# A change to a kernel

A Trainium2 kernel in raw Bass for eight cores. Each change is traced through the code before it is run; then its result is given, and at the end why.

## The inputs

From the reference program:

~~~python
kernel_name = 'mk_macaron_d1_jaxref_r4_b54d39'
_drawn_inputs = setup_inputs
def setup_inputs(seed: int=0):
    np.random.seed(seed)
    _w = jnp.asarray
    def _L0_attn_setup():
        import jax, jax.numpy as jnp
        import numpy as np
        D_MODEL = 256
        NUM_HEADS = 16
        D_K = D_MODEL // NUM_HEADS
        THETA = 10000.0
        NEG_INF = -1000000000.0
        def _rope(x, positions):
            half = D_K // 2
            inv_freq = 1.0 / THETA ** (jnp.arange(0, D_K, 2, dtype=jnp.float32) / D_K)
            angles = positions.astype(jnp.float32)[:, None] * inv_freq
            cos, sin = (jnp.cos(angles), jnp.sin(angles))
            xe = x[..., 0::2]
            xo = x[..., 1::2]
            re = xe * cos - xo * sin
            ro = xe * sin + xo * cos
            return jnp.stack([re, ro], axis=-1).reshape(x.shape).astype(x.dtype)
        key = jax.random.key(seed)
        ks = jax.random.split(key, 5)
        sigma = np.sqrt(2.0 / (D_MODEL + D_MODEL))
        x = jax.random.normal(ks[0], (2, 512, D_MODEL), dtype=jnp.float32)
        mk = lambda k: (sigma * jax.random.normal(k, (D_MODEL, D_MODEL))).astype(jnp.float32)
        return {'x': x, 'Wq': mk(ks[1]), 'bq': jnp.zeros((D_MODEL,), jnp.float32), 'Wk': mk(ks[2]), 'bk': jnp.zeros((D_MODEL,), jnp.float32), 'Wv': mk(ks[3]), 'bv': jnp.zeros((D_MODEL,), jnp.float32), 'Wo': mk(ks[4]), 'bo': jnp.zeros((D_MODEL,), jnp.float32), 'token_positions': jnp.arange(512, dtype=jnp.int64) if jax.config.jax_enable_x64 else jnp.arange(512, dtype=jnp.int32)}
    _L0_attn_in = _L0_attn_setup()
    def _L0_ffn_setup():
        import jax, jax.numpy as jnp
        import numpy as np
        TOP_K = 2
        key = jax.random.key(seed)
        k1, k2, k3 = jax.random.split(key, 3)
        B, S, H, E = (4, 512, 256, 8)
        hidden_states = jax.random.normal(k1, (B, S, H), dtype=jnp.float32)
        Wg = jax.random.normal(k2, (H, E), dtype=jnp.float32) * H ** (-0.5)
        We = jax.random.normal(k3, (E, H, H), dtype=jnp.float32) * H ** (-0.5)
        be = jnp.zeros((E, H), dtype=jnp.float32)
        return {'hidden_states': hidden_states, 'Wg': Wg, 'We': We, 'be': be}
    _L0_ffn_in = _L0_ffn_setup()
    _d = {'L0_attn_x': _L0_attn_in['x'], 'L0_attn_Wq': _L0_attn_in['Wq'], 'L0_attn_bq': _L0_attn_in['bq'], 'L0_attn_Wk': _L0_attn_in['Wk'], 'L0_attn_bk': _L0_attn_in['bk'], 'L0_attn_Wv': _L0_attn_in['Wv'], 'L0_attn_bv': _L0_attn_in['bv'], 'L0_attn_Wo': _L0_attn_in['Wo'], 'L0_attn_bo': _L0_attn_in['bo'], 'L0_attn_token_positions': _L0_attn_in['token_positions'], 'L0_ffn_Wg': _L0_ffn_in['Wg'], 'L0_ffn_We': _L0_ffn_in['We'], 'L0_ffn_be': _L0_ffn_in['be']}
    _x0 = _d['L0_attn_x']
    _d['L0_attn_x'] = jax.random.normal(jax.random.fold_in(jax.random.key(seed), 1), (16, 1024, 256), dtype=_x0.dtype)
    del _x0
    return _d
def setup_inputs(seed=0):
    import zlib
    import numpy as np
    out = dict(_drawn_inputs(seed))
    spreads = {'L0_attn_bq': (0.0, 0.314),
     'L0_attn_bk': (0.0, 0.393),
     'L0_attn_bv': (0.0, 0.1),
     'L0_attn_bo': (0.0, 0.1),
     'L0_ffn_be': (0.0, 0.1)}
    factors = {}
    for name, (base, spread) in spreads.items():
        noise = np.random.default_rng([zlib.crc32(name.encode()), seed]).standard_normal(out[name].shape)
        drawn = base * np.exp(spread * noise) if base else spread * noise
        out[name] = jnp.asarray(drawn.astype(out[name].dtype))
    for name, factor in factors.items():
        out[name] = (out[name] * factor).astype(out[name].dtype)
    return out
~~~

## The kernel

This version passes the check below. Parts that the changes do not touch are left out, as marked.

~~~python
from contextlib import ExitStack
import numpy as np
import concourse.bass as bass
from concourse import mybir
F32 = mybir.dt.float32
FR = mybir.dt.float32r
U32 = mybir.dt.uint32
ALU = mybir.AluOpType
ACT = mybir.ActivationFunctionType
P = 128
CORES = 8
BATCHES = 16
B, S, D = BATCHES // CORES, 1024, 256
H, DK, E = 16, 16, 8
KC = D // P
UNIT = 512
TILES = UNIT // P
UNITS = B * S // UNIT
HG = 4
GROUPS = H // HG
ALL_GROUPS = B * GROUPS
KT = S // P
MT = HG * KT
EPS = 1e-5
THETA = 10000.0
MASKED = -1e30
# ... lines 27 to 33 stand in the diff
    __getattr__ = dict.__getitem__
    __setattr__ = dict.__setitem__
class Chain:
    def __init__(self, eng, sem):
        self.eng, self.sem, self.k = eng, sem, 0
    def done(self, ins):
        ins.then_inc(self.sem, 1)
        self.k += 1
    def wait(self):
        self.eng.wait_ge(self.sem, self.k)
class Arena:
    def __init__(self, nc, start):
        self.nc, self.at = nc, start
    def take(self, name, shape, dt=F32):
        size = int(np.prod(shape[1:])) * 4
        tensor = self.nc.alloc_sbuf_tensor_at(name, shape, dt, offset=self.at)
        self.at += -(-size // 32) * 32
        return tensor
def rows(ap, unit):
    return ap[:, bass.ds(unit * TILES, TILES), :]
def exists(unit):
    return 0 <= unit < UNITS
LAG = 2
SLOTS = 4
BANKS = 4
HALF = MT // 2
QT = KT // 2
def max_items():
    halves = [[(j, qt, head) for qt in range(QT) for head in range(HG)] for j in range(2)]
# ... lines 63 to 68 stand in the diff
    return head, j * QT + qt
def max_column(item):
    j, qt, head = item
    return j * HALF + (head % 2 * PAIRS + head // 2) * QT + qt
def max_count(item):
    return [i for i in ITEMS if turned_half(i) is None].index(item) + 1
def turned_half(item):
    return {"turn0": 0, "turn1": 1}.get(item)
def chunks(item):
    return 1 if turned_half(item) is not None or tile_place(item)[1] < QT else 2
def max_ring():
    ring, pos = {}, 0
    for item in ITEMS:
        size = 1 if turned_half(item) is None and chunks(item) == 1 else 2
        ring[item] = (pos, size)
        pos += size
    assert all(p % size == 0 for p, size in ring.values())
    return ring, pos
def score_plan():
    return [(j, kt, max(0, kt - 4 * j) * P, kt >= 4 * j) for j in range(2) for kt in range(4 * j + 4)]
LAST = ("sswsmswosmmsssmswsssmwwsssssssssw"
        "ossswsswsssssswsswssssssswsssssssw")
def front_order(plan):
    done = len(ITEMS) - CARRY
    work = {"s": [("score", r, (h, h)) for r in range(len(plan)) for h in range(HG)],
            "w": [("weigh", (r - LAG) % len(plan), 0) for r in range(len(plan))],
            "o": [("sums", 1, 1), ("sums", 0, 0)],
# ... lines 96 to 109 stand in the diff
            due = (r * HG + place + 1) * len(pieces) // scores
            member = None
# ... lines 112 to 119 stand in the diff
            if place == 1:
                order.append(("weigh", (r - LAG) % len(plan), 0))
# ... lines 122 to 128 stand in the diff
N_STAGES = {"attend0": 0, "turn0": 0, "turn1": 6, "turn2": 7, "turn3": 9, "attend1": 10, "attend2": 13,
            "attend3": 16, "turn_a": 21, "a_hi": 25, "bias": 28, "proj": 32, "a_lo": 42, "rs": 49, "x2": 52,
            "norm": 66}
V_STAGES = {"turn": 7, "hi": 14, "lo": 15, "router": 16, "logits": 19, "gates": 28, "first0": 30, "top": 34,
            "logits_out": 41, "acc": 46, "gap": 48, "bias": 48, "gates_out": 50, "first1": 50}
N_START, V_START = (23, 75), (83,)
class Kernel:
    def __init__(self, nc, ctx, args):
        self.nc, self.ctx = nc, ctx
        (self.x, self.Wq, self.bq, self.Wk, self.bk, self.Wv, self.bv, self.Wo, self.bo,
         self.Wg, self.We, self.be, self.cos, self.sin, self.out) = args
        tiled = lambda ap: ap.rearrange("(n p) d -> p n d", p=P)
        scratch = lambda name, shape: nc.dram_tensor(name, shape, F32, kind="Internal").ap()
        self.x_v = tiled(self.x.rearrange("b s d -> (b s) d"))
        self.out_v = tiled(self.out.rearrange("b s d -> (b s) d"))
        self.x1_v, self.v_v = tiled(scratch("x1", (B * S, D))), tiled(scratch("v", (B * S, D)))
        self.qs = scratch("q_split", (B, 2, DK, 2, H, S // 2))
        self.ks = scratch("k_split", (B, 2, DK, H, S))
        self.os = scratch("o_sums", (B, GROUPS, HG, DK + 1, S))
        self.place()
        self.w, self.a, self.b, self.c = self.weights(), self.phase_a(), self.phase_b(), self.phase_c()
    def sem(self, name):
        return self.ctx.enter_context(self.nc.semaphore(name))
    def sems(self, tag, names):
        return State(**{n: self.sem(f"{n}_{tag}") for n in names.split()})
    def place(self):
        nc = self.nc
        m = self.mem = State()
        a = m.a = State()
        c = m.c = State()
        token_tiles = lambda arena, name: arena.take(name, [P, TILES, D])
        turned_parts = lambda arena, name: [arena.take(f"{name}{k}", [P, KC, UNIT], FR) for k in range(2)]
        square = lambda arena, name: [arena.take(f"{name}{k}", [P, KC, D], FR) for k in range(2)]
        keep = Arena(nc, -(-nc.sbuf_base // 32) * 32)
        m.ident = keep.take("ident", [P, P])
        m.We = [keep.take(f"We{k}", [P, KC, E * D], FR) for k in range(2)]
        m.Wg = [keep.take(f"Wg{k}", [P, KC, P], FR) for k in range(2)]
        m.be = keep.take("be", [P, TILES, D], FR)
        m.Wo = square(keep, "Wo")
        m.iota, m.nhalf = keep.take("iota", [P, E]), keep.take("nhalf", [P, TILES])
        m.iota_int = keep.take("iota_int", [P, E], mybir.dt.int32)
        m.bo, m.bv, m.bqk = keep.take("bo", [P, D]), keep.take("bv", [P, D]), keep.take("bqk", [P, 2, 2])
        m.lT = keep.take("lT", [P, P])
        m.m8, m.i8 = keep.take("m8", [P, TILES, 8]), keep.take("i8", [P, TILES, 8], U32)
# ... lines 173 to 185 left out
        m.Q, m.K = [], []
        def operands(arena):
            for _ in range(2):
                m.Q.append(arena.take(f"Qop{len(m.Q)}", [P, 2, PAIRS, S // 2], FR))
                m.K.append(arena.take(f"Kop{len(m.K)}", [P, PAIRS, S], FR))
        at, b, c0 = (Arena(nc, keep.at) for _ in range(3))
# ... lines 192 to 197 left out
        at, b = Arena(nc, b.at), Arena(nc, b.at)
# ... lines 199 to 203 left out
        at, b, c0 = Arena(nc, at.at), Arena(nc, at.at), Arena(nc, at.at)
# ... lines 205 to 216 left out
        at, b = Arena(nc, at.at), Arena(nc, at.at)
        a.odd.append(token_tiles(at, "odda1"))
        a.acc.append(token_tiles(at, "acca1"))
        m.V1 = [b.take(f"V1{g}", [P, KT, HG, 2 * DK]) for g in range(2)]
        assert at.at == b.at
        at, b = Arena(nc, at.at), Arena(nc, at.at)
# ... lines 223 to 232 left out
        m.W = [b.take(f"W{n}", [P, HG, 512]) for n in range(SLOTS)]
# ... lines 234 to 260 left out
    def sp_spread_bias(self, sp):
        m, w = self.mem, self.w
        sp.wait_ge(w.small_ready, 1)
        for i in range(TILES):
            for n, part in enumerate((0, 0, 1)):
                row = 32 * i + E * n
                sp.dma_start(m.be[row:row + E, i, :].bitcast(F32),
                             m.be_parts[part][:].bitcast(F32)).then_inc(w.bias_spread, 16)
    def pool_constants(self, pool):
# ... lines 270 to 272 left out
        pool.affine_select(out=m.ident[:], in_=m.ident[:], compare_op=ALU.not_equal, fill=1.0,
# ... lines 274 to 303 left out
    def dve_small(self, dve):
        m, w = self.mem, self.w
        own = Chain(dve, w.own)
        def split(hi, lo, src):
            own.done(dve.tensor_copy(hi, src))
            own.wait()
            own.done(dve.tensor_tensor(lo, src, hi.bitcast(F32), ALU.subtract))
# ... lines 311 to 315 left out
        own.wait()
        dve.drain().then_inc(w.small_ready, 1)
# ... lines 318 to 335 left out
    def dve_moments(self, dve, own, src, ln, i):
        own.done(dve.bn_stats(ln.st[:, i, :], src[:, i, :]))
    def dve_mv(self, dve, own, ln, n):
        own.wait()
        for i in range(TILES):
            own.done(dve.bn_aggr(ln.mv[:, i, :], ln.st[:, i, :]))
        own.wait()
        if n > 0:
            dve.wait_ge(ln.rs_ready, n)
        own.done(dve.tensor_scalar(ln.ve[:], ln.mv[:, :, 1], EPS, None, ALU.add))
        dve.tensor_scalar(ln.nm[:], ln.mv[:, :, 0], -1.0, None, ALU.mult).then_inc(ln.mv_ready, 1)
    def pool_rs(self, pool, ln, own, n):
# ... lines 348 to 350 left out
        own.done(pool.tensor_tensor(ln.rs[:], ln.ve[:], self.mem.nhalf[:], ALU.pow))
        own.wait()
# ... lines 353 to 367 left out
    def turn(self, pe, s, src, bank, pair, signal):
# ... lines 369 to 382 left out
    def pe_experts(self, pe, s, u, i, half):
        m = self.mem
        tile = u * TILES + i
        for c in (2 * half, 2 * half + 1):
            if tile == 0 and s is self.a:
# ... lines 388 to 392 left out
    def pe_turn_unit(self, pe, s, v):
        for pair in range(2):
# ... lines 395 to 397 left out
            self.turn(pe, s, s.ln.xn, pair, pair, s.turned)
# ... lines 399 to 426 left out
    def dve_router(self, dve, s, own, v):
# ... lines 428 to 430 left out
        for i in range(TILES):
            own.done(dve.max(m.m8[:, i, :], L[:, i, 0:E]))
        own.wait()
        for i in range(TILES):
            own.done(dve.max_index(m.i8[:, i, :], m.m8[:, i, :], L[:, i, 0:E]))
        dve.tensor_tensor(m.d[:], m.m8[:, :, 1], m.m8[:, :, 0], ALU.subtract).then_inc(s.gap_ready, 1)
        own.wait()
        own.done(dve.tensor_copy(m.top[:], m.i8[:, :, 0:2]))
        dve.wait_ge(s.e2_ready, v + 1)
        own.done(dve.tensor_scalar(m.den[:], m.e2[:], 2.0, 2.0, ALU.mult, ALU.add))
        own.wait()
        own.done(dve.reciprocal(m.g[:, :, 0], m.den[:]))
        own.wait()
        own.done(dve.tensor_tensor(m.g[:, :, 1], m.e2[:], m.g[:, :, 0], ALU.mult))
        wide = [P, TILES, 2, E]
        own.done(dve.tensor_tensor(m.hot[:], m.iota[:].unsqueeze(1).unsqueeze(1).to_broadcast(wide),
                                   m.top[:].unsqueeze(3).to_broadcast(wide), ALU.is_equal))
        own.wait()
        own.done(dve.tensor_tensor(m.G[:], m.hot[:], m.g[:].unsqueeze(3).to_broadcast(wide), ALU.mult))
        own.wait()
        gates = m.gates[v % 2]
        own.done(dve.tensor_tensor(gates[:], m.G[:, :, 0, :], m.G[:, :, 1, :], ALU.add))
        own.wait()
        own.done(dve.tensor_copy(m.Gh[:], gates[:]))
        own.wait()
        own.done(dve.tensor_copy(m.Gw[:, :, 0:E], m.Gh[:].bitcast(F32)))
        own.done(dve.tensor_copy(m.Gw[:, :, 2 * E:3 * E], m.Gh[:].bitcast(F32)))
# ... lines 458 to 484 left out
    def dve_combine(self, dve, s, own, u, i, half):
# ... lines 486 to 490 left out
        for c in (2 * half, 2 * half + 1):
            if c:
                own.wait()
            dve.wait_ge(s.experts, tile * 4 + c + 1)
            own.done(dve.scalar_tensor_tensor(out=acc, in0=s.psE[:, c, 0:D], scalar=gates[:, i, 2 * c:2 * c + 1],
# ... lines 496 to 499 left out
            else:
                dve.wait_ge(s.combined, tile * 4 + c)
                ins = dve.scalar_tensor_tensor(out=odd, in0=s.psE[:, c, D:2 * D], scalar=gate, in1=odd,
# ... lines 503 to 531 left out
        at = bass.ds(p % 2 * UNIT, UNIT)
# ... lines 533 to 561 left out
    def pe_tail(self, pe):
        m, s, w = self.mem, self.a, self.w
        def turn(p):
            for pair in range(2):
# ... lines 566 to 568 left out
                self.turn(pe, s, s.ln2.xn, 2 + pair, pair, s.turned2)
# ... lines 570 to 590 left out
        return {"turn": turn, "project_q": lambda p: project(p, 0), "project_k": lambda p: project(p, 1),
                "project_v": project_v}
    def pe_step_a(self, pe, u):
# ... lines 594 to 618 left out
        if exists(p):
            tail["turn"](p)
# ... lines 621 to 711 left out
    def rotate(self, eng, own, t, p, signal):
        m, s = self.mem, self.a
        at = slice(p % 2 * UNIT, (p % 2 + 1) * UNIT)
# ... lines 715 to 717 left out
        for e in range(2):
            own.done(eng.tensor_tensor(m.prod[t][0][:], m.raw[t][0][:], (m.cos, m.sin)[e][:, at], ALU.mult))
            own.done(eng.tensor_tensor(m.prod[t][1][:], m.raw[t][1][:], (m.sin, m.cos)[e][:, at], ALU.mult))
            own.wait()
# ... lines 722 to 757 left out
    def dve_tail(self, dve, own):
        m, s = self.mem, self.a
        def stats(p):
            for i in range(TILES):
                dve.wait_ge(s.summed, TILES * p + i + 1)
                self.dve_moments(dve, own, s.acc[p % 2], s.ln2, i)
            self.dve_mv(dve, own, s.ln2, p)
        def lo(p):
            for pair in range(2):
                dve.wait_ge(s.hi2, 2 * p + pair + 1)
                a = slice(pair * 2 * P, (pair + 1) * 2 * P)
                dve.tensor_tensor(m.x2T[1][:, :, a], self.turned_view(s, 2 + pair),
                                  m.x2T[0][:, :, a].bitcast(F32), ALU.subtract).then_inc(s.lo2, 1)
        return {"stats": stats, "lo": lo, "rotate_q": lambda p: self.rotate(dve, own, 0, p, s.rot_q),
                "lo_q": lambda p: self.split_lo(dve, 0, p)}
    def dve_step_a(self, dve, own, u):
        m, s, tail = self.mem, self.a, self.dve_tail(dve, own)
# ... lines 775 to 809 left out
        if exists(v):
            if v >= 2:
                dve.wait_ge(s.x1_stored[v % 2], 16 * (v // 2))
                dve.wait_ge(s.ln2.xn_ready, 2 * v - 2)
            self.dve_acc_set(dve, s, v)
        if exists(p):
            tail["lo_q"](p)
        if u == 0:
            for square in range(2, 4):
                self.dve_square(dve, square)
        if exists(u):
            self.dve_combine(dve, s, own, u, 3, 0)
            self.dve_combine(dve, s, own, u, 3, 1)
    def fill(self, tail, step):
        for place, item in enumerate(ITEMS[:FILL]):
            for stage, at in TAIL_AT.items():
                if at == place and stage in tail:
                    tail[stage](UNITS - 1)
            step(0, item)
    def phase_b(self):
        m = self.mem
        s = self.sems("b", "v_loaded v_spread setup own_p scores_m maxed nb_ready m_turned m_out scores exps kept "
                      "rows_used sums_out own_d")
        s.qk_loaded, s.rows_set = ([self.sem(f"{n}{g}") for g in range(BUFFERS)] for n in ("qk_loaded", "rows_set"))
        s.o_stored, s.m_loaded = ([self.sem(f"{name}{n}") for n in range(2)] for name in ("o_stored", "m_loaded"))
        s.plan = score_plan()
        s.R, s.diag = len(s.plan), sum(r[3] for r in s.plan)
        s.orders = [step_order(s.plan, g) for g in range(ALL_GROUPS)]
        s.ring, s.ring_length = max_ring()
        assert GROUPS * s.ring_length % BANKS == 0
        s.psM = m.ps[0][:].rearrange("p b n -> p (b n)")
        s.psS, s.psO = [m.ps[1][:, n, :] for n in range(3)], m.ps[1][:, 3, :]
        return s
    def columns(self, g, item, width):
        c = (self.b.ring_length * g + self.b.ring[item][0]) % BANKS * 512
        return slice(c, c + width)
    def last_user(self, item):
        s = self.b
        p = s.ring[item][0] + s.ring[item][1] - 1 - BANKS
        for back in range(2):
            for other, (q, size) in s.ring.items():
                if q <= p + back * s.ring_length < q + size:
                    return other, back
    def sp_load_qk(self, sp, g):
# ... lines 854 to 862 stand in the diff
            both_q, both_k = q.rearrange("t d j h n -> (t d) j h n"), k.rearrange("t d h n -> (t d) h n")
            for dst, src in ((m.Q[n][at:at + 2 * DK], both_q), (m.Q[n][at + 2 * DK:at + 3 * DK], q[0]),
                             (m.K[n][at:at + DK], k[0]), (m.K[n][at + DK:at + 3 * DK], both_k)):
                sp.dma_start(dst.bitcast(F32), src).then_inc(s.qk_loaded[n], 16)
    QK_LOADS = 16 * 8
    def sp_load_v(self, sp, b):
        sp.dma_start(self.mem.Vraw[:], self.v_v[:, bass.ds(b * KT, KT), :]).then_inc(self.b.v_loaded, 16)
    def sp_load_maxima(self, sp, g, j):
        m, s = self.mem, self.b
        sp.wait_ge(s.m_out, 2 * g + j + 1)
        for member in range(2):
            for part in range(2):
                at, of = member * PAIR + QK_ROWS + part, part * HALF + member * HALF // 2
                row = m.Q[g % BUFFERS][at:at + 1, j].bitcast(F32)
                sp.dma_start(row.rearrange("p h (t n) -> p (h t) n", n=P),
                             m.mT[j][of:of + HALF // 2, :].bitcast(F32)).then_inc(s.m_loaded[j], 16)
    M_LOADS = 16 * 4
    def sp_store_sums(self, sp, g):
        m, s = self.mem, self.b
        sp.wait_ge(s.sums_out, 2 * g + 2)
        for h in range(HG):
            sp.dma_start(self.os[g // GROUPS, g % GROUPS, h],
                         m.O[g % 2][32 * h:32 * h + DK + 1, :]).then_inc(s.o_stored[g % 2], 16)
    def sp_step_b(self, sp, g):
        s = self.b
        b, hg = divmod(g, GROUPS)
        self.sp_load_maxima(sp, g, 1)
        if g + 3 < ALL_GROUPS:
            self.sp_load_qk(sp, g + 3)
        if g > 0:
            self.sp_store_sums(sp, g - 1)
        if hg == 2 and b + 1 < B:
            sp.wait_ge(s.v_spread, g + 2)
            self.sp_load_v(sp, b + 1)
        if g + 1 < ALL_GROUPS:
            self.sp_load_maxima(sp, g + 1, 0)
    def pool_rows(self, pool, own, n):
        for at in (PAIR // 2, PAIR + PAIR // 2):
            own.done(pool.memset(self.mem.Q[n][at:at + PAIR // 2].bitcast(F32), 0.0))
# ... lines 902 to 907 stand in the diff
        own.wait()
        pool.affine_select(out=m.mask[:, S - P:S], in_=m.mask[:, S - P:S], compare_op=ALU.is_ge, fill=MASKED,
                           base=0, pattern=[[-1, P]], channel_multiplier=1).then_inc(s.setup, 1)
    def pool_spread_v(self, pool, g):
        m, s = self.mem, self.b
        b, hg = divmod(g, GROUPS)
        pool.wait_ge(s.v_loaded, 16 * b + 16)
        if g == 0:
            pool.wait_ge(self.a.consts, self.CONSTS)
        if g >= 2:
            pool.wait_ge(s.rows_used, s.R * (g - 1))
        for h in range(HG):
            c = (hg * HG + h) * DK
            ins = pool.tensor_tensor(m.V1[hg % 2][:, :, h, 0:DK], m.Vraw[:, :, c:c + DK],
                                     m.bv[:, c:c + DK].unsqueeze(1).to_broadcast([P, KT, DK]), ALU.add)
        ins.then_inc(s.v_spread, 1)
    def pool_group_1(self, pool, own):
        m, a = self.mem, self.a
        pool.wait_ge(a.summed, TILES * UNITS)
        pool.wait_ge(a.ln2.rs_ready, UNITS)
        pool.wait_ge(a.ln2.xn_ready, 2 * UNITS - 2)
        pool.wait_ge(a.x1_stored[0], 16 * UNITS // 2)
        self.pool_rows(pool, own, 2)
        self.pool_rows(pool, own, 3)
        pool.wait_ge(a.ln2.xn_ready, 2 * UNITS)
        pool.wait_ge(a.x1_stored[1], 16 * UNITS // 2)
        for g in range(2):
            own.done(pool.memset(m.V1[g][:], 1.0))
        own.wait()
    def pool_group_2(self, pool, own):
        a, s = self.a, self.b
        pool.wait_ge(a.v_ready, 2 * UNITS)
        pool.wait_ge(a.rot_q, 2 * UNITS)
        pool.wait_ge(a.rot_k, 2 * UNITS)
        pool.wait_ge(s.kept, s.diag // 2)
        self.pool_rows(pool, own, 4)
        self.pool_rows(pool, own, 5)
    def pool_step_b(self, pool, own, g, front):
        s = self.b
        for place, (kind, r, h) in enumerate(s.orders[g]):
            front(place)
            if kind == "score" and h[1] == HG - 1 and s.plan[r][3]:
                j, kt, c0, diag = s.plan[r]
                pool.wait_ge(s.exps, HG * (g * s.R + r + 1))
                W = self.mem.W[r % SLOTS][:, :, c0:c0 + P]
                pool.affine_select(out=W, in_=W, compare_op=ALU.is_ge, fill=0.0, base=0,
                                   pattern=[[0, HG], [1, P]], channel_multiplier=-1).then_inc(s.kept, 1)
                if r == 3 and g == 0:
# ... lines 956 to 967 stand in the diff
        dve.wait_ge(s.scores_m, g * MT + max_count(item))
        tile = s.psM[:, self.columns(g, item, w)]
        dve.tensor_tensor_reduce(tile, tile, m.mask[:, S - w:S], 1.0, LOWEST, ALU.add, ALU.max,
                                 m.mx[:, column:column + 1]).then_inc(s.maxed, 1)
    def dve_negate(self, dve, own, g, j):
        m, s = self.mem, self.b
        a = slice(j * HALF, (j + 1) * HALF)
        dve.wait_ge(s.maxed, g * MT + (j + 1) * HALF)
        if g > 0:
            dve.wait_ge(s.m_turned, 2 * g - 1 + j)
        own.done(dve.tensor_scalar(m.NB[:, j, 0], m.mx[:, a], -1.0, None, ALU.mult))
# ... lines 979 to 989 stand in the diff
        j = turned_half(item)
        if j is not None:
            act.wait_ge(s.m_turned, 2 * g + j + 1)
            if g > 0:
                act.wait_ge(s.m_loaded[j], self.M_LOADS * g)
            act.activation(m.mT[j][:], s.psM[0:2 * HALF, self.columns(g, item, P)], ACT.Copy).then_inc(s.m_out, 1)
    def act_take_sums(self, act, g, j):
        m, s = self.mem, self.b
        if g == 0 and j == 0:
            act.wait_ge(self.a.qk_stored, 128 * UNITS)
        act.wait_ge(s.rows_used, g * s.R + (4, s.R)[j])
        if j == 0 and g >= 2:
            act.wait_ge(s.o_stored[g % 2], 16 * HG * (g // 2))
        act.activation(m.O[g % 2][:, j * 512:(j + 1) * 512], s.psO, ACT.Copy).then_inc(s.sums_out, 1)
    def act_wait_slot(self, act, n):
        a = self.a
        for t in range(2):
            if n == 0:
                act.wait_ge((a.rot_q, a.rot_k)[t], 2 * UNITS)
            if n == 2:
                act.wait_ge(a.qk_hi[t], 2 * UNITS)
                act.wait_ge(a.qk_lo[t], 2 * UNITS)
        if n == 3:
            act.wait_ge(a.qk_stored, 128 * UNITS)
    def act_step_b(self, act, g, front):
        m, s = self.mem, self.b
        for place, (kind, r, h) in enumerate(s.orders[g]):
            front(place)
            if kind == "score":
                row = g * s.R + r
                head, nth = h
                if row < SLOTS and nth == 0:
                    self.act_wait_slot(act, row)
                act.wait_ge(s.scores, row * HG + nth + 1)
                if nth == 0 and row >= SLOTS:
                    act.wait_ge(s.rows_used, row - SLOTS + 1)
                c0 = s.plan[r][2]
                act.activation(m.W[r % SLOTS][:, head, c0:512], s.psS[(r * HG + nth) % 3][:, c0:512], ACT.Exp,
                               scale=float(DK) ** -0.5).then_inc(s.exps, 1)
            if kind == "max":
                self.act_max(act, g + r, h[0])
            if kind == "sums" and g >= r:
                self.act_take_sums(act, g - r, h)
    def pe_wait_banks(self, pe, g, item):
        s = self.b
        user, back = self.last_user(item)
        if back and g == 0:
            return
        if turned_half(user) is not None:
            pe.wait_ge(s.m_out, 2 * (g - back) + turned_half(user) + 1)
        else:
            pe.wait_ge(s.maxed, (g - back) * MT + max_count(user))
    def pe_max(self, pe, g, item, chunk=None):
        m, s = self.mem, self.b
        if not chunk:
            self.pe_wait_banks(pe, g, item)
        j = turned_half(item)
        if j is not None:
            pe.wait_ge(s.nb_ready, 2 * g + j + 1)
            pe.transpose(s.psM[0:2 * HALF, self.columns(g, item, P)],
                         m.NB[:, j].bitcast(F32).rearrange("p k t -> p (k t)"), m.ident[:]).then_inc(s.m_turned, 1)
            return
        h, qt = tile_place(item)
        n = g % BUFFERS
        if g == 0 and item == ITEMS[0]:
            pe.wait_ge(self.a.combined, 4 * TILES * UNITS)
        if item == ITEMS[0]:
            pe.wait_ge(s.qk_loaded[n], self.QK_LOADS * (g // BUFFERS + 1))
        w, at = (qt + 1) * P, h % 2 * PAIR
        for piece in range(chunks(item)):
            if chunk in (None, piece):
                c = piece * 512
# ... lines 1062 to 1069 stand in the diff
        m, s = self.mem, self.b
        j, kt, c0, diag = s.plan[r]
        head, nth = h
        row, at = (g * s.R + r) * HG + nth, head % 2 * PAIR
        if row == 0:
            pe.wait_ge(self.a.v_out, 2 * UNITS)
            pe.wait_ge(self.a.acc_set, 2 * UNITS)
        if kt == 0 and nth == 0:
            pe.wait_ge(s.m_loaded[j], self.M_LOADS * (g + 1))
# ... lines 1079 to 1086 stand in the diff
        if diag:
            pe.wait_ge(s.kept, g * s.diag + sum(q[3] for q in s.plan[:r + 1]))
        else:
            pe.wait_ge(s.exps, (g * s.R + r + 1) * HG)
        if r == 0:
            pe.wait_ge(s.v_spread, g + 1)
        if kt == 0 and (g > 0 or j > 0):
            pe.wait_ge(s.sums_out, 2 * g + j)
        for h in range(HG):
            ins = pe.matmul(s.psO[32 * h:32 * h + 32, c0:512], m.V1[g % 2][:, kt, h, :],
                            m.W[r % SLOTS][:, h, c0:512], start=(kt == 0), stop=(kt == 4 * j + 3))
        ins.then_inc(s.rows_used, 1)
    def pe_step_b(self, pe, g, front):
        s = self.b
        for place, (kind, r, k) in enumerate(s.orders[g]):
            front(place)
            if kind == "score":
                self.pe_score(pe, g, r, k)
            elif kind == "max":
                self.pe_max(pe, g + r, *k)
            elif kind == "weigh":
                if r < s.R - LAG:
                    self.pe_weigh(pe, g, r)
                elif g > 0:
                    self.pe_weigh(pe, g - 1, r)
    def phase_c(self):
        s = self.ffn_state("c", self.mem.c, self.mem.ps[1], self.mem.ps[0],
                           "o_turned attn_ready a_turned a_hi a_lo proj x2_ready x1_biased")
        s.x1_loaded, s.o_loaded, s.out_stored = ([self.sem(f"{n}{h}") for h in range(2)]
                                                 for n in ("x1_loaded", "o_loaded", "out_stored"))
        return s
    def sp_load_unit(self, sp, v):
        m, s, b = self.mem, self.c, self.b
        if v % 2 == 0:
            for n in range(2):
                sp.wait_ge(b.o_stored[n], 16 * HG * GROUPS // 2 * (v // 2 + 1))
        if v == 0:
            sp.wait_ge(b.exps, (ALL_GROUPS - 2) * b.R * HG)
            for n in range(2):
                sp.wait_ge(self.a.x1_stored[n], 16 * UNITS // 2)
        if v >= 2:
            sp.wait_ge(s.o_turned, TILES * (v - 1))
        src = self.os[v // 2, :, :, :, v % 2 * UNIT:(v % 2 + 1) * UNIT].rearrange("g h r n -> (g h r) n")
        sp.dma_start(m.OT[v % 2][:, 0:self.whole, :], src[0:self.whole * P].rearrange(
# ... lines 1131 to 1148 left out
    def pe_front(self, pe):
        m, s, w = self.mem, self.c, self.w
        def turn_sums(n, i):
            if n == 0 and i == 0:
                pe.wait_ge(self.b.maxed, ALL_GROUPS * MT)
                pe.wait_ge(self.b.m_out, 2 * ALL_GROUPS)
# ... lines 1155 to 1164 left out
        def turn_attn(n):
            pe.wait_ge(s.attn_ready, TILES * n + TILES)
            for pair in range(2):
                self.turn(pe, s, m.attn, 2 + pair, pair, s.a_turned)
# ... lines 1169 to 1178 left out
        def first(half):
            pe.wait_ge(self.b.exps, ALL_GROUPS * self.b.R * HG)
            pe.wait_ge(self.b.sums_out, 2 * ALL_GROUPS)
            self.pe_experts(pe, s, 0, 0, half)
        n_stages = {f"turn{i}": lambda n, i=i: turn_sums(n, i) for i in range(TILES)}
        return ({**n_stages, "turn_a": turn_attn, "proj": proj},
                {"turn": lambda v: self.pe_turn_unit(pe, s, v), "router": lambda v: self.pe_router(pe, s, v),
# ... lines 1186 to 1202 left out
    def pool_front(self, pool, own):
        m, s = self.mem, self.c
        def bias(n):
            pool.wait_ge(s.x1_loaded[n % 2], 16 * (n // 2) + 16)
            for i in range(TILES):
                ins = pool.tensor_tensor(s.X[n % 2][:, i, :], s.X[n % 2][:, i, :], m.bo[:], ALU.add)
            ins.then_inc(s.x1_biased, 1)
        return {"bias": bias, "rs": lambda n: self.pool_rs(pool, s.ln, own, n)}, {}
    def dve_front(self, dve, own):
        m, s = self.mem, self.c
        def attend(n, i):
# ... lines 1214 to 1217 left out
            own.done(dve.reciprocal(m.rc[:, i, :], ps[:, :, DK]))
            own.wait()
# ... lines 1220 to 1246 left out
    def front(self, stages, g):
        todo = {}
        for kind, places, starts in ((0, N_STAGES, N_START), (1, V_STAGES, V_START)):
            for unit, start in enumerate(starts):
                for stage, at in places.items():
                    if stage in stages[kind] and g == ALL_GROUPS - 1:
                        todo.setdefault(start + at, []).append((stages[kind][stage], unit))
# ... lines 1254 to 1263 left out
    def program(self):
# ... lines 1265 to 1267 left out
        def _(sp):
# ... lines 1269 to 1281 left out
            for g in range(ALL_GROUPS):
                self.sp_step_b(sp, g)
                if g == ALL_GROUPS - 2:
                    self.sp_load_unit(sp, 0)
                    self.sp_load_unit(sp, 1)
            self.sp_store_sums(sp, ALL_GROUPS - 1)
# ... lines 1288 to 1292 left out
        def _(pe):
# ... lines 1294 to 1296 left out
            self.fill(self.pe_tail(pe), lambda g, item: self.pe_max(pe, g, item))
            n_stages, v_stages = self.pe_front(pe)
            for g in range(ALL_GROUPS):
                front = self.front((n_stages, v_stages), g)
                self.pe_step_b(pe, g, front)
            for r in range(b.R - LAG, b.R):
                self.pe_weigh(pe, ALL_GROUPS - 1, r)
            self.front_rest(front)
            for u in range(UNITS):
# ... lines 1306 to 1308 left out
                if v:
                    v_stages["turn"](u + 1)
                if u > 0:
                    self.pe_experts(pe, c, u, 0, 1)
                if n:
                    n_stages["turn0"](u + 2)
                    n_stages["turn1"](u + 2)
# ... lines 1316 to 1337 left out
        def _(act):
# ... lines 1339 to 1341 left out
            self.fill(self.act_tail(act), lambda g, item: self.act_max(act, g, item))
            n_stages, v_stages = self.act_front(act)
            for g in range(ALL_GROUPS):
                front = self.front((n_stages, v_stages), g)
                self.act_step_b(act, g, front)
            self.act_take_sums(act, ALL_GROUPS - 1, 1)
# ... lines 1348 to 1353 left out
                if n:
                    n_stages["a_hi"](u + 2)
                if v:
                    v_stages["gates_out"](u + 1)
                if n:
                    n_stages["norm"](u + 2)
        @block.gpsimd
        def _(pool):
            own_a, own_b, own_c = (Chain(pool, x) for x in (a.pool_own, b.own_p, c.pool_own))
            self.pool_constants(pool)
            self.pool_early_b(pool, own_b)
            for u in range(-2, UNITS):
                if u == 1:
                    pool.wait_ge(w.experts_lo, E // 2)
                    pool.wait_ge(w.small_ready, 1)
                    pool.wait_ge(a.summed, TILES)
                    self.pool_rows(pool, own_b, 0)
                    self.pool_rows(pool, own_b, 1)
                self.pool_step_a(pool, own_a, u)
            tail = self.pool_tail(pool, own_a)
            tail["group_1"] = lambda p: self.pool_group_1(pool, own_b)
            self.fill(tail, lambda g, item: None)
            self.pool_spread_v(pool, 0)
            n_stages, v_stages = self.pool_front(pool, own_c)
            for g in range(ALL_GROUPS):
                front = self.front((n_stages, v_stages), g)
                self.pool_step_b(pool, own_b, g, front)
            self.front_rest(front)
            for u in range(UNITS):
                n = exists(u + 2)
                if n:
                    n_stages["bias"](u + 2)
                self.pool_sum(pool, c, u, 0)
                self.pool_sum(pool, c, u, 1)
                if n:
                    n_stages["rs"](u + 2)
                self.pool_sum(pool, c, u, 2)
                self.pool_sum(pool, c, u, 3)
        @block.vector
        def _(dve):
            own_a, own_b, own_c = (Chain(dve, x) for x in (a.own, b.own_d, c.own))
            dve.memset(m.Gw[:], 0.0).then_inc(a.gw_zero, 1)
            dve.wait_ge(a.gw_zero, 1)
            for u in range(-2, UNITS):
# ... lines 1398 to 1404 stand in the diff
                self.dve_step_b(dve, own_b, g, front)
            self.front_rest(front)
            for u in range(UNITS):
                v, n = exists(u + 1), exists(u + 2)
                self.dve_combine(dve, c, own_c, u, 0, 0)
                if v:
                    v_stages["lo"](u + 1)
                self.dve_combine(dve, c, own_c, u, 0, 1)
                if n:
                    n_stages["attend0"](u + 2)
                    n_stages["attend1"](u + 2)
                self.dve_combine(dve, c, own_c, u, 1, 0)
                if n:
                    n_stages["attend2"](u + 2)
                    n_stages["attend3"](u + 2)
                if v:
                    v_stages["top"](u + 1)
                self.dve_combine(dve, c, own_c, u, 1, 1)
                if n:
                    n_stages["a_lo"](u + 2)
                self.dve_combine(dve, c, own_c, u, 2, 0)
                self.dve_combine(dve, c, own_c, u, 2, 1)
                if n:
                    n_stages["x2"](u + 2)
                if v:
                    v_stages["acc"](u + 1)
                self.dve_combine(dve, c, own_c, u, 3, 0)
                self.dve_combine(dve, c, own_c, u, 3, 1)
def macaron_kernel(nc, *args):
    with ExitStack() as ctx:
        Kernel(nc, ctx, args).program()
_INS = ["L0_attn_x", "L0_attn_Wq", "L0_attn_bq", "L0_attn_Wk", "L0_attn_bk", "L0_attn_Wv", "L0_attn_bv",
        "L0_attn_Wo", "L0_attn_bo", "L0_ffn_Wg", "L0_ffn_We", "L0_ffn_be"]
def rope_tables():
    freq = (np.float32(1.0) / np.float32(THETA) ** (np.arange(0, DK, 2, dtype=np.float32) / np.float32(DK)))
    angle = freq.astype(np.float32)[:, None] * np.arange(S, dtype=np.float32)[None, :]
    return [np.ascontiguousarray(np.tile(f(angle).astype(np.float32), (H, 1))) for f in (np.cos, np.sin)]
def kernel(**inputs):
    import concourse.bacc as _bacc
    from concourse.bass_utils import run_bass_kernel_spmd as _run
    nc = _bacc.Bacc("TRN2", target_bir_lowering=False, num_devices=1)
    shared, args = {}, []
    given = [(n, np.ascontiguousarray(inputs[n])) for n in _INS]
    given += list(zip(("rope_cos", "rope_sin"), rope_tables()))
    for name, array in given:
        shape = (B, S, D) if name == "L0_attn_x" else array.shape
        shared[f"in_{name}_dram"] = array
        args.append(nc.dram_tensor(f"in_{name}_dram", shape, mybir.dt.from_np(array.dtype), kind="ExternalInput").ap())
    args.append(nc.dram_tensor("out_0_dram", (B, S, D), F32, kind="ExternalOutput").ap())
# ... lines 1454 to 1458 left out
~~~

## The check

Each version is built for the chip and then run in the instruction-level simulator with its race detector on. The run must end, and the outputs must be finite and agree with the reference within bounds. A version can fail by a data race, a semaphore race, a deadlock, NaN or inf, wrong values, a read of memory that it has not written, or a refusal by the build. The simulator fills memory that was never written with NaN and refuses most reads of bytes that still belong to an earlier tile. The race detector takes semaphore waits and drains, with what follows from them, as order. Queue order serves between TensorE's matmuls and transposes, except in the row-tile case below; on another engine it does not order a compute instruction's write after an earlier compute instruction's read, whatever the distance. It also counts as data races, when nothing orders them, two engines on one PSUM bank and 32-partition quadrant, reads included; two matmuls from different row tiles of one tiling mode into one bank and quadrant; and two Pool instructions in which different Q7 cores both read or both write the same 16 partitions, the cores being counted from each operand's start partition. A wait on an engine's compute instruction covers its earlier compute instructions. Most reads of SBUF or PSUM bytes last written under another tensor's name are refused, padding included.

## Change 1, to the kernel above

~~~diff
--- before.py
+++ after.py
@@ -27,7 +27,6 @@
 LOWEST = -3e38
 PAIR = P // 2
 QK_ROWS = 3 * DK
-SCORE_ROWS = QK_ROWS + 2
 PAIRS = HG // 2
 BUFFERS = 6
 class State(dict):
@@ -63,6 +62,7 @@
     return [*halves[0], "turn0", *halves[1], "turn1"]
 ITEMS = max_items()
 CARRY = 5
+TURN_AFTER = 3
 FILL = 25
 def tile_place(item):
     j, qt, head = item
@@ -96,14 +96,20 @@
             "m": [("max", 0, (item, None)) for item in ITEMS[done:]]}
     order = [work[kind].pop(0) for kind in LAST]
     assert not any(work.values())
-    return order
+    return [x for step in order for x in ((("negate", 0, 1), step) if step[2] == ("turn1", None) else (step,))]
 def step_order(plan, g):
     if g + 1 == ALL_GROUPS:
         return front_order(plan)
     done = FILL if g == 0 else len(ITEMS) - CARRY
     items = [(0, i) for i in ITEMS[done:]] + [(1, i) for i in ITEMS[:len(ITEMS) - CARRY]]
-    pieces = [(back, item, c) for back, item in items for c in range(chunks(item))]
-    scores, order, sent = len(plan) * HG, [], 0
+    pieces = [(back, item, c) for back, item in items for c in range(chunks(item)) if turned_half(item) is None]
+    negated = {}
+    for back, item in items:
+        if turned_half(item) is None:
+            last = back, item, chunks(item) - 1
+        else:
+            negated[last] = back, item
+    scores, order, sent, turns = len(plan) * HG, [], 0, []
     for r in range(len(plan)):
         heads = list(range(HG))
         for place in range(HG):
@@ -112,8 +118,14 @@
             while sent < due:
                 back, item, c = pieces[sent]
                 order.append(("max", back, (item, c)))
-                member = None if turned_half(item) is not None else tile_place(item)[0] % 2
+                member = tile_place(item)[0] % 2
                 sent += 1
+                if turns and sent >= turns[0][0]:
+                    order.append(turns.pop(0)[1])
+                if (back, item, c) in negated:
+                    after, turn = negated[back, item, c]
+                    order.append(("negate", after, turned_half(turn)))
+                    turns.append((sent + TURN_AFTER, ("max", after, (turn, None))))
             head = next((h for h in heads if h % 2 != member), heads[0])
             heads.remove(head)
             order.append(("score", r, (head, place)))
@@ -122,7 +134,7 @@
                 if r in (LAG - 1, LAG + 3):
                     order.append(("sums", 1, 1) if r == LAG - 1 else ("sums", 0, 0))
     assert sent == len(pieces)
-    return order
+    return order + [turn for at, turn in turns]
 TAIL_AT = {"stats": 0, "norm": 3, "hi": 7, "out_q": 8, "out_k": 8, "lo": 8, "out_v": 9, "turn": 10, "rs": 10,
            "project_q": 12, "group_1": 13, "rotate_q": 13, "project_k": 14, "rotate_k": 14, "hi_q": 15,
            "project_v": 15, "lo_q": 17, "lo_k": 18, "hi_k": 21}
@@ -854,9 +866,7 @@
         m, s = self.mem, self.b
         b, hg = divmod(g, GROUPS)
         n = g % BUFFERS
-        sp.wait_ge(s.rows_set[n], 1)
-        if g >= BUFFERS:
-            sp.wait_ge(s.exps, (g - BUFFERS + 1) * s.R * HG)
+        sp.wait_ge(s.rows_set[n], g // BUFFERS + 1)
         for member in range(2):
             heads, at = slice(hg * HG + member, (hg + 1) * HG, 2), member * PAIR
             q, k = self.qs[b, :, :, :, heads, :], self.ks[b, :, :, heads, :]
@@ -902,6 +912,14 @@
             own.done(pool.memset(self.mem.K[n][at:at + PAIR // 2].bitcast(F32), 1.0))
         own.wait()
         pool.drain().then_inc(self.b.rows_set[n], 1)
+    def pool_rows_again(self, pool, own, n):
+        s = self.b
+        pool.wait_ge(s.exps, (n + 1) * s.R * HG)
+        for at in (PAIR // 2, PAIR + PAIR // 2):
+            own.done(pool.memset(self.mem.Q[n][at:at + PAIR // 2].bitcast(F32), 0.0))
+            own.done(pool.memset(self.mem.K[n][at:at + PAIR // 2].bitcast(F32), 1.0))
+        own.wait()
+        pool.drain().then_inc(s.rows_set[n], 1)
     def pool_early_b(self, pool, own):
         m, s = self.mem, self.b
         own.done(pool.memset(m.mask[:], 0.0))
@@ -956,12 +974,10 @@
                     self.pool_group_2(pool, own)
                 if r == 3 and g + 1 < ALL_GROUPS:
                     self.pool_spread_v(pool, g + 1)
+                if r == 3 and 1 <= g <= ALL_GROUPS - BUFFERS:
+                    self.pool_rows_again(pool, own, g - 1)
     def dve_max(self, dve, own, g, item):
         m, s = self.mem, self.b
-        j = turned_half(item)
-        if j is not None:
-            self.dve_negate(dve, own, g, j)
-            return
         w, column = (tile_place(item)[1] + 1) * P, max_column(item)
         if g == 0 and item == ITEMS[0]:
             dve.wait_ge(s.setup, 1)
@@ -979,11 +995,18 @@
         own.wait()
         dve.scalar_tensor_tensor(out=m.NB[:, j, 1], in0=m.mx[:, a], scalar=-1.0, in1=m.NB[:, j, 0].bitcast(F32),
                                  op0=ALU.mult, op1=ALU.subtract).then_inc(s.nb_ready, 1)
+    def dve_fill(self, dve, own, g, item):
+        if turned_half(item) is None:
+            self.dve_max(dve, own, g, item)
+        else:
+            self.dve_negate(dve, own, g, turned_half(item))
     def dve_step_b(self, dve, own, g, front):
         s = self.b
         for place, (kind, r, k) in enumerate(s.orders[g]):
             front(place)
-            if kind == "max" and k[1] in (None, 0):
+            if kind == "negate":
+                self.dve_negate(dve, own, g + r, k)
+            if kind == "max" and k[1] in (None, 0) and turned_half(k[0]) is None:
                 self.dve_max(dve, own, g + r, k[0])
     def act_max(self, act, g, item):
         m, s = self.mem, self.b
@@ -1062,8 +1085,8 @@
                 cols = min(512, max(w - c, 256))
                 to = self.columns(g, item, c).stop
                 ins = pe.matmul(s.psM[:, to:to + cols],
-                                m.Q[n][at:at + QK_ROWS, item[0], h // 2, qt % QT * P:(qt % QT + 1) * P],
-                                m.K[n][at:at + QK_ROWS, h // 2, c:c + cols], start=True, stop=True)
+                                m.Q[n][at:at + PAIR, item[0], h // 2, qt % QT * P:(qt % QT + 1) * P],
+                                m.K[n][at:at + PAIR, h // 2, c:c + cols], start=True, stop=True)
                 if piece == chunks(item) - 1:
                     ins.then_inc(s.scores_m, 1)
     def pe_score(self, pe, g, r, h):
@@ -1079,8 +1102,8 @@
         if row >= 3:
             pe.wait_ge(s.exps, row - 2)
         c, Q, K = min(c0, 256), m.Q[g % BUFFERS], m.K[g % BUFFERS]
-        pe.matmul(s.psS[row % 3][:, c:512], K[at:at + SCORE_ROWS, head // 2, kt * P:(kt + 1) * P],
-                  Q[at:at + SCORE_ROWS, j, head // 2, c:512], start=True, stop=True).then_inc(s.scores, 1)
+        pe.matmul(s.psS[row % 3][:, c:512], K[at:at + PAIR, head // 2, kt * P:(kt + 1) * P],
+                  Q[at:at + PAIR, j, head // 2, c:512], start=True, stop=True).then_inc(s.scores, 1)
     def pe_weigh(self, pe, g, r):
         m, s = self.mem, self.b
         j, kt, c0, diag = s.plan[r]
@@ -1398,7 +1421,7 @@
                 if u == -1:
                     self.dve_small(dve)
                 self.dve_step_a(dve, own_a, u)
-            self.fill(self.dve_tail(dve, own_a), lambda g, item: self.dve_max(dve, own_b, g, item))
+            self.fill(self.dve_tail(dve, own_a), lambda g, item: self.dve_fill(dve, own_b, g, item))
             n_stages, v_stages = self.dve_front(dve, own_c)
             for g in range(ALL_GROUPS):
                 front = self.front((n_stages, v_stages), g)
~~~

### Trace

1. The diff, hunk by hunk.
 - `SCORE_ROWS` is removed, and `TURN_AFTER = 3` is added.
 - `front_order` puts a `("negate", 0, 1)` step before the turn1 step.
 - `step_order` takes the turned items out of `pieces`, emits "negate" right after the last piece of a half, and queues the turn for `sent + TURN_AFTER`. Leftover turns are appended at the end.
 - `sp_load_qk` drops its `exps` wait and asks for `rows_set[n] >= g // BUFFERS + 1`.
 - `pool_rows_again` memsets Q and K rows 32..63 and 96..127. It is called at r == 3 for g = 1, 2.
 - `dve_max` loses its negate branch. `dve_fill` and the "negate" kind take it over.
 - Both the max and the score matmuls contract over `PAIR` = 64 rows instead of 48 and 50. They touch Q, K, psM and psS.
 - The DVE fill call uses `dve_fill`.

2. Rows of the wider matmuls. Per member, rows 0..47 of Q and K are loaded by `sp_load_qk`. Rows 48 and 49 of Q come from `sp_load_maxima`, and the rest come from the memsets: 0.0 in Q and 1.0 in K. Are Q rows 48 and 49 zero when the max matmul of half j runs? `sp_load_maxima` writes only `[:, j]`, after `m_out >= 2g+j+1`. That follows the transpose, hence NB, hence `maxed` for all of that half. In a first use the rows are therefore zero during the maxima and hold the maxima during the scores. Every row is written; this closes.

3. Second use of a buffer. BUFFERS = 6 and ALL_GROUPS = 8, so groups 6 and 7 reuse n = 0 and 1. `1 <= g <= ALL_GROUPS - BUFFERS` gives g = 1, 2 and n = 0, 1. `rows_set[n]` reaches 2, and the load for group 6 asks for 6 // 6 + 1 = 2. The Pool wait `exps >= (n+1)*48` covers the scores of group n, and through PE its loads. The count closes on `self.pool_rows_again(pool, own, g - 1)`.

4. Pool neighbours of the new memsets. Just before them on Pool stands `pool_spread_v(g + 1)`, whose `tensor_tensor` writes V1 on partitions 0..127, so its core 2 writes partitions 32..47. The new memset starts at partition 32, so its core 0 writes those partitions. Is there a wait on `v_spread` between them? The only wait is `exps >= 48` at g = 1, and Pool has already waited for 4*(12+3+1) = 64. Nothing orders the two. The Trainium skill's GPSIMD page says that consecutive Pool instructions are no barrier between Q7 cores, and the check counts such a pair as a race. `pool_group_2`, by contrast, waits on `kept` before its `pool_rows`. This is a fault, met in step g = 1 if the run gets there.

5. The ring, by hand. ITEMS has 16 items of half 0, turn0, 16 items of half 1, and turn1, which makes 34. In `max_ring`, half-0 items take size 1 at positions 0..15. turn0 takes 16 and 17. Half-1 items have qt 4..7, two chunks and size 2, at 18, 20, ... 48. turn1 takes 50 and 51. The length is 52, and bank = position mod 4.

6. `step_order(plan, 0)`: done = FILL = 25. `items` is (0, items 25..33) then (1, items 0..28). Items 25..32 have two pieces each, so 16 pieces precede the half's end. `negated` holds (0, item 32, chunk 1) for turn1. When that piece is sent, `sent` = 16. "negate" is appended, and `turns.append((sent + TURN_AFTER, ...))` stores 19.

7. The next pieces are items 0, 1 and 2 of group 1, one chunk each. After item 0 `sent` = 17, and after item 1 it is 18. Item 2 is appended first, then `sent` = 19 and `if turns and sent >= turns[0][0]` appends turn1. The PE order is thus ..., max item 0, max item 1, max item 2, transpose turn1, with scores in between.

8. Does item 2 of group 1 need the banks of turn1? In `last_user(item 2)`, position 2 and size 1 give p = 2 + 1 - 1 - 4 = -2. With back = 0 nothing holds -2. With back = 1, -2 + 52 = 50, and turn1 at (50, 2) holds it. So `user` = turn1 and back = 1. `pe_max` is called with g + r = 1, so `if back and g == 0` does not return. PE then runs `pe.wait_ge(s.m_out, 2 * (g - back) + turned_half(user) + 1)`, which is `m_out >= 2`.

9. Who can raise `m_out` to 2? Group 0 raises it once for turn0 (in the fill, item 16 of the first 25) and once for turn1. ACT's increment for turn1 waits on `m_turned >= 2*0 + 1 + 1 = 2`. That comes only from PE's transpose of turn1, which stands behind item 2 in PE's own program. PE's wait stalls PE's stream, so the transpose is never issued. ACT's order has the turn in the same place and cannot help. No other increment of `m_out` is printed.

10. Could the threshold close with a different piece order? `chunk` is 0 for item 2, so `if not chunk: self.pe_wait_banks(...)` runs. `due` only sets where scores fall among the pieces, and does not change the order of pieces and turns. Items 0 and 1 have p = -4 and -3, which map to 48 and 49. Both belong to item 32, whose `maxed` DVE supplies, so they pass. Only the third piece is stuck.

11. The same test for turn0 of group 1. It is due three pieces after item 15: item 17 chunk 0, item 17 chunk 1, then item 18 chunk 0. Item 18 is at (20, 2), p = 17, held by turn0 at (16, 2) with back = 0. It would wait for `m_out` of turn0, whose transpose again comes later. The cycle repeats at every turn in `step_order`.

12. Remaining places. The fill uses ITEMS in order, with turn0 directly after item 15, and `dve_fill` negates there, so the fill is sound. `front_order` places negate directly before turn1 and keeps its order. DVE's "negate" in step 0 waits for `maxed` of the half, which the matmuls already sent supply. None of these opens the cycle.

13. Weighing. The circular wait in step g = 0 (PE waits for `m_out` 2, which needs PE's own later transpose) is certain on every schedule. It comes before the Pool core race at g = 1, which is never reached. The operand rows and reuse counts hold. The forecast is a deadlock, with PE stopped at max item 2 of group 1.

Verdict before the run: it deadlocks (chance of passing: 2 in 100).

### Result

The version deadlocked.

~~~text
DeadlockException: Deadlock detected!
simulate(): machine quiescent with 28 timeline(s) still parked — deadlock:
  core 0 I-1522: parked on SemWait { wait: SyncWait { sync_type: semaphore, id: 169, ant_name: Some("m_out_b"), wait_mode: sem_ge_imm, wait_value: Some(2), wait_reg: None }, receive_overhead_ns: 29 }
  core 0 I-347: parked on SemWait { wait: SyncWait { sync_type: semaphore, id: 169, ant_name: Some("m_out_b"), wait_mode: sem_ge_imm, wait_value: Some(2), wait_reg: None }, receive_overhead_ns: 0 }
  core 0 I-4402: parked on SemWait { wait: SyncWait { sync_type: semaphore, id: 168, ant_name: Some("m_turned_b"), wait_mode: sem_ge_imm, wait_value: Some(2), wait_reg: None }, receive_overhead_ns: 8 }
  core 0 I-5635: parked on SemWait { wait: SyncWait { sync_type: semaphore, id: 171, ant_name: Some("exps_b"), wait_mode: sem_ge_imm, wait_value: Some(36), wait_reg: None }, receive_overhead_ns: 35 }
[cut]
~~~

## Trying a fix

Steps 7 to 9: `m_out_b` wait 2 is PE's bank wait and SP's turn1 maxima load; `m_turned_b` 2 is ACT; `exps_b` 36 is Pool at r = 8. The message is cut. The turn must precede the third piece; step 4's race needs a wait too.

~~~diff
--- before.py
+++ after.py
@@ -63,5 +63,5 @@
 ITEMS = max_items()
 CARRY = 5
-TURN_AFTER = 3
+TURN_AFTER = 2
 FILL = 25
 def tile_place(item):
@@ -916,4 +916,5 @@
         s = self.b
         pool.wait_ge(s.exps, (n + 1) * s.R * HG)
+        pool.wait_ge(s.v_spread, n + 3)
         for at in (PAIR // 2, PAIR + PAIR // 2):
             own.done(pool.memset(self.mem.Q[n][at:at + PAIR // 2].bitcast(F32), 0.0))
~~~

With 2, turn1 precedes item 2 and turn0 precedes item 18, the first pieces that need their banks; items 0, 1 and 17 need only `maxed`. In step g = n + 1 the spread just issued makes `v_spread` n + 3, so the new Pool wait is met and covers Pool's earlier instructions. The left risk is the extra negate step in `front_order`, which shifts the front stages by one place against left-out lines. Chance of passing: 85 in 100.

The patched version passed the check.

The pass confirms that the circular wait is gone, though not on a chip, where the patched version was not run. The patch cures it and keeps the early "negate" and the delayed turn. It gives up one piece of that delay, and Pool now waits for the V spread before its new memsets. No run tested the `v_spread` wait alone. The one-place shift of the front stages, which rested on left-out lines, did no harm in this run.

## Why change 1 failed

The deciding rule comes from the code: a queue cannot wait for its own later instruction, so a turn has to be issued before the first piece that takes over its banks. Before the change each turn was itself a piece in ring order, which put it ahead of every later user of its banks. A chip would hang on the same semaphores (not run).

The trace in hindsight. The forecast was right. Steps 7 to 9 decided it, and they hold. The result settles the question of step 8. The race named in step 4 was never reached; the patched version does not have it, since `pool.wait_ge(s.v_spread, n + 3)` asks for 3 at g = 1, which covers the spread issued just before. Whether the checker would have reported this race was not run. The cause of the deadlock rests on no left-out lines.

To carry over. When a change delays an instruction that frees ring banks, find, for every piece now placed before it, the last user of its banks, and check that no such piece waits, directly or through another engine (here ACT's `m_out`), for the delayed instruction behind it on the same queue.
